# A change to a kernel

A Trainium2 kernel in raw Bass. Each change is traced through the code before it is run; then its result is given, and at the end why.

## The inputs

From the reference program:

~~~python
kernel_name = 'mk_seq_postln_d1_jaxref_r8_41af75'
~~~

The reference program's inputs, by name, type and shape:

~~~text
L0_attn_hidden_states: float32 [8, 512, 128]
L0_attn_W_in: float32 [512, 128]
L0_attn_conv_w: float32 [256, 4]
L0_attn_conv_b: float32 [256]
L0_attn_log_dt: float32 [256]
L0_attn_log_A_real: float32 [256, 8]
L0_attn_A_imag: float32 [256, 8]
L0_attn_C_re: float32 [256, 8]
L0_attn_C_im: float32 [256, 8]
L0_attn_D: float32 [256]
L0_attn_W_out: float32 [128, 256]
L0_ffn_gate_w: float32 [8, 128]
L0_ffn_gate_b: float32 [8]
L0_ffn_expert_bias: float32 [8]
L0_ffn_w1: float32 [8, 128, 512]
L0_ffn_b1: float32 [8, 512]
L0_ffn_w2: float32 [8, 512, 128]
L0_ffn_b2: float32 [8, 128]
~~~

## The kernel

This version passes the check below. Parts that the changes do not touch are left out, as marked.

~~~python
import math
from contextlib import ExitStack
import numpy as np
import concourse.bass as bass
from concourse import mybir
F32 = mybir.dt.float32
I32 = mybir.dt.int32
U32 = mybir.dt.uint32
ALU = mybir.AluOpType
ACT = mybir.ActivationFunctionType
AX = mybir.AxisListType
P = 128
BATCH, SEQ, DM = 8, 512, 128
CHAN, STATES, TAPS = 256, 8, 4
EXPERTS, DFF = 8, 512
TOKENS = BATCH * SEQ
CHUNK = P
CHUNKS = SEQ // CHUNK
TILES = TOKENS // P
PAIRS = TILES // 2
GH = 8
STRIPS, STRIP = 4, 32
PAIR = GH // STRIPS
GROUPS = CHAN // GH
LAGS = CHUNKS - 1
SCOLS = LAGS * BATCH
KLEN = CHUNK + 1
KROW = 2 * CHUNK
BLOCKS = TILES + EXPERTS - 1
# ... lines 30 to 34 left out
FILLS = (5, 5, 5, 4)
KINDS = EXPERTS + 1
# ... lines 37 to 43 left out
ROW = DM + 4
TOKEN_COL = DM
NO_TOKEN = 1 << 17
FCH = DFF // P
EPS = 1e-5
MAGIC = float(1.5 * 2 ** 23)
# ... lines 50 to 59 stand in the diff
FIRST = 2 * GH
EARLY = 14
UP_BANKS, SLOT_BANKS, DOWN_BANKS = (0, 1, 4, 5), (2, 3), (6, 7)
AHEAD = 2
HT_LEAD, F1_LEAD = 3, 2
ROWS_RING, OUT_RING, STAGE_RING, DEEP = 12, 12, 4, 4
X1_RING = 8
assert EARLY_BLOCKS == ROWS_RING and BLOCKS == 3 * ROWS_RING + 3
def wait_past(engine, semaphore, count):
    if not isinstance(count, int) or count > 0:
        engine.wait_ge(semaphore, count)
def wait_apart(engine, semaphore, count):
    if not isinstance(count, int) or count > 0:
        engine.wait_ge(semaphore, count)
# ... lines 74 to 82 stand in the diff
    with ctx:
        def sb(name, shape, dt=F32):
            return ctx.enter_context(nc.sbuf_tensor(name, shape, dt))
        def sem(name):
# ... lines 87 to 99 stand in the diff
        Ctab = CR[:, :].rearrange("p (g j) -> p g j", g=GROUPS)
# ... lines 101 to 106 stand in the diff
        decay = RE[:, 0:3 * 2048].rearrange("p (m c) -> p m c", m=LAGS)
        XT = sb("XT", [P, A_BATCH, XPAD + SEQ])
        Win = sb("Win", [P, 2 * CHAN])
# ... lines 110 to 116 stand in the diff
        prm = EN[:, 2816:2976].rearrange("p (i g) -> p i g", i=5)
        sm = EN[:, 2048:2816].rearrange("p (i g) -> p i g", i=24)
        smt = EN[:, 3584:3584 + 2 * GROUPS].rearrange("p (i g) -> p i g", i=2)
        quarter = sb("quarter", [P, 1])
        tau = sb("tau", [P, LAGS])
        jrow = EN[:, 2976:2976 + KLEN]
        phase = sb("phase", [P, 1])
# ... lines 124 to 134 stand in the diff
        Wo = Wx[:, :, :].rearrange("p t c -> p (t c)")[:, 0:2 * (DM + EXPERTS)].rearrange("p (j c) -> p j c", j=2)
        gwT = sb("gwT", [P, EXPERTS])
        gbias = sb("gbias", [P, 3, EXPERTS])
        XG = EN[:, 2816:3328].rearrange("p (k h t) -> p k h t", k=2, h=GH)
        YT = EN[:, 3328:3840].rearrange("p (k c) -> p k c", k=2)
        GT = RW[:, 0:2048].rearrange("p (s k c) -> p s k c", s=2, k=4)
# ... lines 141 to 146 left out
        ssq = sb("ssq", [P, 2, 4])
        sd = sb("sd", [P, 2, 4])
        rs = sb("rs", [P, 2, 4])
        LG = EN[:, 3712:3744].rearrange("p (k e) -> p k e", k=4)
        first = EN[:, 3744:3776].rearrange("p (k e) -> p k e", k=4)
        top = EN[:, 3776:3784].rearrange("p (i k) -> p i k", i=2)
        def late(at, shape, dt=F32):
# ... lines 154 to 159 left out
        brow = EN[:, 2200:2200 + BLOCKS + 1]
        row_steps = EN[:, 2240:2240 + (BLOCKS + 1) * KINDS].rearrange("p (b e) -> p b e", e=KINDS)
        back = EN[:, 2608:2608 + KINDS]
        base = EN[:, 2624:2624 + KINDS]
# ... lines 164 to 183 left out
        WS = stage_home[:, 0:STAGE_RING * DFF].rearrange("p (s c) -> p s c", s=STAGE_RING)
        HT = stage_home[:, 2048:2048 + DEEP * DFF].rearrange("p (s c) -> p s c", s=DEEP)
# ... lines 186 to 201 left out
        s_gwp = sem("gate_weights_centred")
        s_gw = sem("gate_weights_copied")
# ... lines 204 to 210 left out
        s_const = sem("constants_ready")
        s_pstep = sem("pool_step")
# ... lines 213 to 230 left out
        s_sel = sem("selectors_ready")
        s_kp = sem("kernel_rows_summed")
        s_kx = sem("kernel_rows_ready")
        s_kd = sem("kernel_rows_stored")
# ... lines 235 to 237 left out
        s_zlast = sem("last_gates_projected")
        s_silu = sem("silu_table_loaded")
# ... lines 240 to 247 stand in the diff
        s_bw = sem("state_turns_step")
        s_bs = sem("state_sines_ready")
        s_ba = sem("state_turns_absolute")
        s_be = sem("state_decay_ready")
        s_t = [sem(f"toeplitz_loaded{k}") for k in range(T_SLOTS)]
        s_bc = sem("group_tables_ready")
        s_s = sem("states_summed")
        s_v = sem("states_ready")
        s_y = sem("group_done")
        s_yc = sem("mixer_output_copied")
# ... lines 258 to 268 left out
        s_fill = sem("slots_emptied")
# ... lines 270 to 300 left out
        LOG_DT, LOG_A, A_IM, C_RE, C_IM = range(5)
# ... lines 302 to 330 left out
        def _(sp):
# ... lines 332 to 352 left out
            for b in range(A_BATCH, BATCH):
                turns = FILLS[b - A_BATCH]
                sp.wait_ge(s_a, (b - A_BATCH) * 2 + 2)
                load_batch(sp, b)
                sp.dma_start(rows_of[:, filled:filled + turns, :],
# ... lines 358 to 379 stand in the diff
            for n in range(QUADS - A_BATCH):
                sp.wait_ge(s_o, n * 4 + 4)
                load_batch(sp, n)
            last_row = EMPTY_ROW
            def load_slots(n, row):
# ... lines 385 to 388 left out
                sp.dma_start(XS[:, slot, :], slots_dram[bass.ds(row, P), :]).then_inc(s_xs[slot], 16)
# ... lines 390 to 400 left out
            for g in range(4, BLOCKS, 4):
                if g == EARLY_BLOCKS:
                    sp.wait_ge(s_be2, 2)
                    sp.wait_ge(s_first, 2)
                    for n in range(EARLY_QUADS, QUADS):
                        sp.wait_ge(s_sc[(n + A_BATCH) % BATCH], 64)
                rows = table_values(sp, first_row, g, last_row)
                experts = table_values(sp, bexp, g, EXPERTS - 1)
                for k in range(min(4, BLOCKS - g)):
                    load_slots(g + k, rows[k])
                    stage_weights(sp, g + k, experts[k])
            for k in range(OUT_RING):
                sp.wait_ge(s_out[k], 16 * ((BLOCKS - 1 - k) // OUT_RING + 1))
# ... lines 414 to 424 stand in the diff
            nc.gpsimd.memset(empties.rearrange("p (n c) -> p n c", c=ROW)[:, :, TOKEN_COL].bitcast(U32), NO_TOKEN)\
              .then_inc(s_empty, 1)
            nc.gpsimd.affine_select(out=mask16[:, :], in_=mask16[:, :], compare_op=ALU.is_ge, fill=0.0, base=0,
                                    pattern=[[-STRIP // 2, 2], [-STRIP, STRIPS], [-STATES, PAIR]], channel_multiplier=1).then_inc(s_pstep, 1)
            pool.wait_ge(s_pstep, 3)
            nc.gpsimd.affine_select(out=mask16[:, :], in_=mask16[:, :], compare_op=ALU.is_ge, fill=0.0, base=STATES - 1,
                                    pattern=[[STRIP // 2, 2], [STRIP, STRIPS], [STATES, PAIR]], channel_multiplier=-1).then_inc(s_pstep, 1)
            pool.wait_ge(s_pstep, 4)
            nc.gpsimd.tensor_tensor(mask8[:, :], mask16[:, 0:GH], mask16[:, GH:2 * GH], ALU.add).then_inc(s_const, 1)
            nc.gpsimd.memset(Sel, 0.0).then_inc(s_sel0, 1)
            nc.gpsimd.memset(Kx[:, :, :], 0.0).then_inc(s_const, 1)
            nc.gpsimd.memset(ident[:, :], 1.0)
            nc.gpsimd.memset(epscol[:, :], EPS)
            nc.gpsimd.memset(quarter[:, :], QUARTER).then_inc(s_pstep, 1)
            pool.wait_ge(s_pstep, 5)
            nc.gpsimd.affine_select(out=ident[:, :], in_=ident[:, :], compare_op=ALU.is_equal, fill=0.0, base=0,
                                    pattern=[[-1, P]], channel_multiplier=1).then_inc(s_const, 1)
            def group_tables(r, k):
# ... lines 443 to 453 stand in the diff
            def up_or_down(view, first_up, step_up, first_down, step_down):
                pairs = view.rearrange("p (q r) -> p r q", r=2)
                for r, at, step in ((0, first_up, step_up), (1, first_down, step_down)):
                    nc.gpsimd.iota(pairs[:, r, :], [[step, EXPERTS // 2]], base=at, channel_multiplier=0,
                                   allow_small_or_imprecise_dtypes=True)
            up_or_down(ebase, 0, REGION, 1 - REGION, -REGION)
            up_or_down(free_row, 0, REGION, 1 - REGION, -REGION)
            up_or_down(base[:, 0:EXPERTS], 0, REGION, REGION - P, REGION)
            up_or_down(back[:, 0:EXPERTS], -P, 0, P, 0)
            nc.gpsimd.memset(base[:, EXPERTS:], float(EMPTY_ROW))
            nc.gpsimd.memset(back[:, EXPERTS:], 0.0)
            nc.gpsimd.memset(row_steps[:, :, EXPERTS:], 0.0)
            for r, step in ((0, P), (1, -P)):
# ... lines 467 to 473 stand in the diff
            for k in range(2):
                group_tables(0, k)
            with pool.Fori(1, GROUPS // 2) as r:
# ... lines 477 to 479 left out
            def apart(columns):
                pauses[0] += 1
                nc.gpsimd.memset(pause[:, 0:columns], 0.0).then_inc(s_pause, 1)
# ... lines 483 to 491 left out
            def store(n):
# ... lines 493 to 496 left out
                pool.indirect_dma_start(
                    out_rows, bass.IndirectOffsetOnAxis(XS[:, n % ROWS_RING, TOKEN_COL:TOKEN_COL + 1].bitcast(U32), 0),
                    F[:, slot, :], None, bounds_check=TOKENS - 1, oob_is_err=False).then_inc(s_out[slot], 16)
            nc.gpsimd.memset(before, 0.0).then_inc(s_cconst, 1)
# ... lines 501 to 507 stand in the diff
            nc.gpsimd.memset(carry.rearrange("p (e k) -> p e k", e=EXPERTS)[:, :, 0], 0.0).then_inc(s_oc, 1)
            nc.gpsimd.memset(cnt[:, 5, EXPERTS:], 0.0)
            nc.gpsimd.memset(cnt[:, 1, EXPERTS:], MANY)
            nc.gpsimd.memset(x1_tokens[:, :, TOKEN_COL + 1:], 0.0)
            nc.gpsimd.iota(x1_tokens[:, :, TOKEN_COL].bitcast(U32), [[P, TILES]], base=0, channel_multiplier=1)\
# ... lines 513 to 526 left out
            for n in range(BLOCKS):
                store(n)
        @block.scalar
        def _(act):
            act.dma_start(Win[:, :], w_in_t).then_inc(s_win, 16)
# ... lines 532 to 538 stand in the diff
            act.wait_ge(s_ang, 1)
            nc.scalar.activation(smt[:, :, :], smt[:, :, :], ACT.Sin, scale=TWO_PI).then_inc(s_sin1, 1)
            def c_decay(groups):
                for g in groups:
                    last = nc.scalar.activation(Ctab[:, g, :], jrow[:, :], ACT.Exp, scale=sm[:, AR, g:g + 1])
                last.then_inc(s_ce, 1)
# ... lines 545 to 547 left out
            nc.scalar.activation(sm[:, PHI, :], sm[:, RAT, :], ACT.Arctan).then_inc(s_atan, 1)
            nc.scalar.activation(sm[:, T4, :], sm[:, T3, :], ACT.Sqrt).then_inc(s_hyp, 1)
# ... lines 550 to 572 left out
            def c_sines(half):
                part = turnsC[:, half * 16:half * 16 + 16, :].rearrange("p g j -> p (g j)")
                act.wait_ge(s_ct, half + 1)
                nc.scalar.activation(part, part, ACT.Sin, scale=TWO_PI).then_inc(s_cs, 1)
            def c_turns(half):
                act.wait_ge(s_phi, 1)
                for g in range(half * 16, half * 16 + 16):
                    last = nc.scalar.activation(turnsC[:, g, :], jrow[:, :], ACT.Identity, scale=sm[:, TURNS, g:g + 1],
# ... lines 581 to 606 left out
            keep_z(3, 1)
            act.wait_ge(s_bw, LAGS * 6)
# ... lines 609 to 628 stand in the diff
            act.wait_ge(s_xb, PAIRS)
            group_input(0, 1)
            act.wait_ge(s_silu, 1)
            act.wait_ge(s_z, PAIRS)
            def gate_silu(r):
                part = Z[:, bass.ds(r * 2 * GH, 2 * GH), :].rearrange("p c t -> p (c t)")
# ... lines 635 to 644 stand in the diff
            for k in range(2):
                group_product(GROUPS // 2 - 1, k)
            def copy_gated(s):
                at = quad_of(s, 0)
                if at:
                    n, slot, batch = at
                    wait_past(act, s_o, n * 4 - 4)
                    for j in range(2 if n else 1):
                        act.wait_ge(s_tp, n * 4 + (j * 2 + 2))
                        nc.scalar.activation(GT[:, slot, j * 2:j * 2 + 2, :].rearrange("p k c -> p (k c)"), bank[j],
                                             ACT.Copy).then_inc(s_gt, 1)
# ... lines 656 to 721 left out
        def _(dve):
            steps = [0]
            def done(instruction):
                steps[0] += 1
                instruction.then_inc(s_vstep, 1)
                dve.wait_ge(s_vstep, steps[0])
            tt = nc.vector.tensor_tensor
            ts = nc.vector.tensor_scalar
            stt = nc.vector.scalar_tensor_tensor
# ... lines 731 to 738 stand in the diff
            done(stt(v(AI), v(DT), TURN, prm[:, A_IM, :], ALU.mult, ALU.mult))
            nc.vector.tensor_copy(v(TURNS), v(AI)).then_inc(s_dec, 2)
            done(ts(smt[:, 1, :], v(AI), 0.5, None, ALU.mult))
            done(nc.vector.tensor_copy(smt[:, 0, :], v(AI)))
            done(ts(sm[:, T1:T1 + 2, :], smt[:, :, :], MAGIC, MAGIC, ALU.add, ALU.subtract))
            tt(smt[:, :, :], smt[:, :, :], sm[:, T1:T1 + 2, :], ALU.subtract).then_inc(s_ang, 1)
            dve.wait_ge(s_win, 16)
            dve.wait_ge(s_cwb, 2)
            for j in range(2):
                tt(Wx[:, j * 2:j * 2 + 2, :], Win[:, 0:CHAN].unsqueeze(1).to_broadcast([P, 2, CHAN]),
                   bank[6 + j][:, :].rearrange("p (t c) -> p t c", t=2), ALU.mult).then_inc(s_wx, 1)
# ... lines 750 to 756 left out
            def state_turns(i, step):
                lag = tau[:, LAG_ORDER[i] - 1:LAG_ORDER[i]]
                for half in range(2):
                    row = turns_row[:, half * 1024:half * 1024 + 1024].rearrange("p (s q) -> p s q", s=2)
                    part = Btab[:, LAG_ORDER[i] - 1, half * 2:half * 2 + 2, :, :, :].rearrange("p s r n g -> p s r (n g)")
                    cosine, sine = part[:, :, 0, :], part[:, :, 1, :]
                    if step:
                        dve.wait_ge(s_bw, i * 6 + ((step - 1) * 2 + half + 1))
                    if step == 0:
                        ts(cosine, row, lag, MAGIC, ALU.mult, ALU.add).then_inc(s_bw, 1)
                    elif step == 1:
                        ts(cosine, cosine, MAGIC, None, ALU.subtract).then_inc(s_bw, 1)
                    elif step == 2:
                        stt(sine, row, lag, cosine, ALU.mult, ALU.subtract).then_inc(s_bw, 1)
                    else:
                        stt(cosine, sine, -1.0, sine, ALU.mult, ALU.max).then_inc(s_bt, 1)
            dve.wait_ge(s_cb, 16)
# ... lines 774 to 779 stand in the diff
            done(nc.vector.reciprocal(v(T2), v(T1)))
            done(stt(v(EM1), v(TH), 2.0, v(T2), ALU.mult, ALU.mult))
            done(ts(v(ER), v(EM1), 1.0, None, ALU.add))
            dve.wait_ge(s_sin1, 1)
            done(stt(v(CM1), smt[:, 1, :], -2.0, smt[:, 1, :], ALU.mult, ALU.mult))
# ... lines 785 to 827 left out
            dve.wait_ge(s_const, 1)
            ts(v(PHI), v(PHI), phase[:, :], None, ALU.add).then_inc(s_phi, 1)
# ... lines 830 to 838 stand in the diff
                part, whole = turnsC[:, half * 16:half * 16 + 16, :], wholeC
                done(ts(whole, part, MAGIC, MAGIC, ALU.add, ALU.subtract))
                tt(part, part, whole, ALU.subtract).then_inc(s_ct, 1)
            def c_table(half):
                part = slice(half * 16, half * 16 + 16)
                dve.wait_ge(s_ce, 2)
                dve.wait_ge(s_cs, half + 1)
                tt(Ctab[:, part, :], Ctab[:, part, :], turnsC[:, part, :], ALU.mult).then_inc(s_c, 1)
# ... lines 847 to 873 left out
            bias(3, 0)
            dve.wait_ge(s_const, 2)
# ... lines 876 to 885 stand in the diff
            for at, signal in ((slice(0, FIRST), s_xfirst), (slice(FIRST, CHAN), s_xb)):
                tt(x_pairs[:, at, 1, :, BATCH - 1:].rearrange("p c j b -> p j (c b)"),
                   bank[X_BANKS[3]][:, :].rearrange("p (j c) -> p j c", j=2)[:, :, at],
                   cbias[:, at].unsqueeze(1).to_broadcast([P, 2, at.stop - at.start]), ALU.add).then_inc(signal, 1)
# ... lines 890 to 927 stand in the diff
                if at:
                    n, slot, batch = at
                    dve.wait_ge(s_sd, n + 1)
                    nc.vector.reciprocal(rs[:, slot, :], sd[:, slot, :]).then_inc(s_rs, 1)
# ... lines 932 to 983 left out
            def kinds_of(at, end):
                count = end - at
                shape = [P, count, KINDS]
# ... lines 987 to 998 left out
            def experts_of_blocks(at, end):
                count, each_kind, each_block, over, under, rows = kinds_of(at, end)
# ... lines 1001 to 1007 left out
            def rows_of_kinds(at, end):
                count, each_kind, each_block, over, under, rows = kinds_of(at, end)
                tt(c(4), c(4) if at else c(3), back, ALU.mult)
                done(tt(under, under, over, ALU.subtract))
                done(tt(c(4), c(4), base, ALU.add))
            def rows_of_blocks(at, end):
                count, each_kind, each_block, over, under, rows = kinds_of(at, end)
                done(tt(rows, row_steps[:, 0:count, :], each_kind(c(4)), ALU.add))
                done(tt(rows, rows, under, ALU.mult))
# ... lines 1017 to 1023 stand in the diff
            nc.vector.memset(rs[:, 0, :], 1.0).then_inc(s_f1, F1_LEAD)
            dve.wait_ge(s_f1, F1_LEAD)
            ts(full_from[:, 0, :], ebase, 1.0 / P, 0.5 - 0.5 / P, ALU.mult, ALU.add)
            done(ts(full_from[:, 1, :], ebase, 1.0 / P, 0.5 - 0.5 / P - (P - 1.0) / P, ALU.mult, ALU.add))
            dve.wait_ge(s_tp, 4)
            nc.vector.tensor_copy(GT[:, 0, 2:4, :].rearrange("p k c -> p (k c)"), bank[1]).then_inc(s_gt, 1)
# ... lines 1030 to 1046 left out
            def scales_of(n):
                last = min(n + 1, BLOCKS - 1)
                part = slice(n % DEEP, last % DEEP + 1)
# ... lines 1050 to 1092 left out
        def _(pe):
# ... lines 1094 to 1098 left out
            def project(i, k):
# ... lines 1100 to 1107 left out
                def project_x(j):
                    chunk = k % 2 * 2 + j
                    for tap in range(TAPS):
                        at = chunk * CHUNK + tap
                        last = mm(bank[X_BANKS[k]][:, j * CHAN:(j + 1) * CHAN], XT[:, slot, at:at + CHUNK], Wx[:, tap, :],
# ... lines 1113 to 1116 left out
                if n < PAIRS - 1:
                    for j in range(2):
                        last = project_x(j)
                        if n >= 2:
                            last = project_z(j)
# ... lines 1122 to 1132 left out
            for j in range(2):
                mm(bank[6 + j][:, :], one_row[:, :], cw_row[:, j * 512:j * 512 + 512], start=True, stop=True).then_inc(s_cwb, 1)
# ... lines 1135 to 1140 left out
            pe.wait_ge(s_pad, 1)
            steps = [(i, k) for i in range(4) for k in range(4)]
# ... lines 1143 to 1218 stand in the diff
                    n, slot, batch = at
                    for k in range(4):
                        wait_past(pe, s_gt, n * 2 + (k // 2 - 1))
                        for j in range(2):
                            at = (k % 2) * 256 + j * P
                            last = nc.tensor.transpose(bank[k // 2][:, at:at + P], X[:, j * P:j * P + P, batch + k * BATCH],
                                                       ident[:, :])
                        last.then_inc(s_tp, 1)
            def output_projection(s):
                at = quad_of(s, 1)
                if at:
# ... lines 1230 to 1234 left out
                    for k in range(4):
# ... lines 1236 to 1238 left out
                        for j in range(2):
                            last = mm(projected(slot, k), GT[:, slot, k, j * P:j * P + P], Wo[:, j, :], start=False,
                                      stop=(j == 1))
                        last.then_inc(s_o, 1)
            def count(s):
# ... lines 1244 to 1316 left out
def kernel(**inputs):
# ... lines 1318 to 1322 left out
    def by_group(x):
        return x.reshape((GH, GROUPS) + x.shape[1:]).swapaxes(0, 1).reshape(x.shape)
# ... lines 1325 to 1329 left out
    laid = {
        "hidden_t": hidden.transpose(2, 0, 1),
        "w_in_t": _np.concatenate([by_group(w_in[:CHAN]), by_group(w_in[CHAN:])]).T,
        "conv_w": by_group(a["L0_attn_conv_w"]).T,
        "conv_b": by_group(a["L0_attn_conv_b"])[None],
# ... lines 1335 to 1341 stand in the diff
        "expert_bias": a["L0_ffn_expert_bias"][None],
        "w1": a["L0_ffn_w1"],
        "b1": a["L0_ffn_b1"].reshape(EXPERTS, FCH, P).transpose(2, 0, 1).reshape(P, EXPERTS * FCH),
        "w2": a["L0_ffn_w2"].reshape(EXPERTS, FCH, P, DM).transpose(2, 0, 1, 3).reshape(P, EXPERTS * FCH * DM),
        "b2": a["L0_ffn_b2"].reshape(1, EXPERTS * DM),
# ... lines 1347 to 1352 left out
        args.append(nc.dram_tensor(name, x.shape, _mybir.dt.from_np(x.dtype), kind="ExternalInput").ap())
# ... lines 1354 to 1357 left out
~~~

## The check

Each version is built for the chip and then run in the instruction-level simulator with its race detector on. The run must end, and the outputs must be finite and agree with the reference within bounds. A version can fail by a data race, a semaphore race, a deadlock, NaN or inf, wrong values, a read of memory that it has not written, or a refusal by the build. The simulator fills memory that was never written with NaN and refuses most reads of bytes that still belong to an earlier tile.

## Change 1, to the kernel above

~~~diff
--- before.py
+++ after.py
@@ -50,10 +50,13 @@
 TWO_PI = 6.2831850
 QUARTER = float(math.pi / 2)
 TURN = float(1.0 / (2.0 * math.pi))
-T_SLOTS = 8
+T_SLOTS = 4
+T_HOMES = (1, 3, 0, 2)
+POOL_LAGS = 2
+HALF = P // 2
 LAG_ORDER = (3, 1, 2)
 X_BANKS, Z_BANKS = (4, 5, 0, 1), (2, 3, 6, 7)
-LEAD = 3
+PRODUCT_BANKS, TURNED_BANKS, STATE_BANKS = (4, 0), (2, 3), (6, 7)
 WARMING = 3
 A_BATCH = 4
 XPAD = TAPS - 1
@@ -74,9 +77,10 @@
         engine.nop(nofuse=True)
 def build(nc, hidden_t, w_in_t, conv_w, conv_b, states, d_skip, w_out, gate_w_t,
           gate_b, expert_bias, w1, b1, w2, b2, out):
-    kext = nc.dram_tensor("kernel_rows", [CHAN, KROW], F32).ap()
+    kext = nc.dram_tensor("kernel_rows", [P, KROW, 2], F32).ap()
     rows_dram = nc.dram_tensor("decay_and_turns", [2, P * GROUPS], F32).ap()
-    toeplitz = bass.AP(kext.tensor, 0, [[1, P], [KROW, CHAN], [1, CHUNK]])
+    def toeplitz(pair, first, columns):
+        return bass.AP(kext.tensor, pair * GH * KROW * 2 + first * 2, [[2, HALF], [KROW * 2, GH], [1, 2 * columns]])
     slots_dram = nc.dram_tensor("dispatched_rows", [SLOT_ROWS, ROW], F32).ap()
     out_rows = out.rearrange("b l d -> (b l) d")
     ctx = ExitStack()
@@ -87,13 +91,13 @@
             return ctx.enter_context(nc.semaphore(name))
         banks = ctx.enter_context(nc.psum_tensor("banks", [P, 8 * 512], F32))
         bank = [banks[:, i * 512:(i + 1) * 512] for i in range(8)]
-        def backwards(i, at, count):
-            return bass.AP(banks[:, :].tensor, i * 512 + at, [[8 * 512, P], [CHUNK, count], [-1, CHUNK]])
+        def both_backwards(k):
+            return bass.AP(banks[:, :].tensor, PRODUCT_BANKS[k] * 512 + CHUNK - 1, [[8 * 512, P], [512, 2], [-1, CHUNK]])
         X = sb("X", [P, CHAN, TILES])
         Z = sb("Z", [P, CHAN, TILES])
         BR = sb("BR", [P, 3 * 4096])
         CR = sb("CR", [P, GROUPS * KLEN])
-        TR = sb("TR", [P, T_SLOTS * GH * CHUNK])
+        TR = sb("TR", [P, T_SLOTS * GH * 2 * CHUNK])
         RE = sb("RE", [P, 4096 + 3840])
         RW, EN = RE[:, 0:4096], RE[:, 4096:]
         Btab = BR[:, :].rearrange("p (m s r n g) -> p m s r n g", m=3, s=STRIPS, r=2, g=GROUPS)
@@ -101,6 +105,7 @@
         turnsC = BR[:, 0:GROUPS * KLEN].rearrange("p (g j) -> p g j", g=GROUPS)
         wholeC = BR[:, GROUPS * KLEN:GROUPS * KLEN + 16 * KLEN].rearrange("p (g j) -> p g j", g=16)
         Tring = TR[:, :].rearrange("p (s h u) -> p s h u", s=T_SLOTS, h=GH)
+        Tpairs = TR[:, :].rearrange("p (s h u j) -> p s h u j", s=T_SLOTS, h=GH, j=2)
         Sel = TR[:, 0:1024].rearrange("p (g c) -> p g c", g=GROUPS)
         decay_row = RW[:, 0:2048]
         turns_row = RW[:, 2048:4096]
@@ -110,7 +115,7 @@
         Wx = sb("Wx", [P, TAPS, CHAN])
         cbias = sb("cbias", [P, CHAN])
         BC = Wx[:, :, :].rearrange("p t c -> p (t c)").rearrange("p (k m c) -> p k m c", k=2, m=4)
-        V = Win[:, 0:2 * GH * SCOLS].rearrange("p (k h c) -> p k h c", k=2, h=GH)
+        V = Win[:, 0:2 * PAIR * TILES].rearrange("p (k h c) -> p k h c", k=2, h=PAIR)
         empties = TR[:, 1024:1024 + FILL_ROWS * ROW]
         cw_row = TR[0:1, 5120:5120 + TAPS * CHAN]
         one_row = TR[0:1, 6144:6144 + P]
@@ -124,11 +129,12 @@
         epscol = sb("epscol", [P, 1])
         mask16 = sb("mask16", [P, 2 * GH])
         mask8 = sb("mask8", [P, GH])
-        Kx = TR[:, 4096:4096 + 2 * KROW].rearrange("p (j c) -> p j c", j=2)
+        maskp = sb("maskp", [P, PAIR])
+        Kx = TR[:, 4096:4096 + 2 * KROW].rearrange("p (c j) -> p c j", j=2)
         dskip = sb("dskip", [P, 2])
         ident = sb("ident", [P, P])
         LATE = 2048 + 384
-        before = Win[:, 2 * GH * SCOLS:]
+        before = Win[:, 3 * P:]
         ones = EN[:, 2048:2176]
         w_out_d = cbias[:, :]
         centre = sb("centre", [P, DM + EXPERTS])
@@ -240,8 +246,9 @@
         s_xg = sem("group_input_ready")
         s_tm = sem("toeplitz_multiplied")
         s_yt = sem("product_copied")
-        s_yt0 = sem("first_product_zeroed")
-        s_cc = sem("output_table_ready")
+        s_ap = sem("states_applied")
+        s_tz = sem("toeplitz_zeroed")
+        s_bl = sem("last_lag_table_ready")
         s_zs = sem("gates_ready")
         s_z = sem("z_ready")
         s_bt = sem("state_turns_ready")
@@ -358,22 +365,21 @@
                              empties.unsqueeze(1).to_broadcast([P, turns, FILL_ROWS * ROW])).then_inc(s_fill, 16)
                 filled += turns
             sp.wait_ge(s_kx, 3)
-            sp.dma_start(kext.rearrange("(j p) c -> p j c", p=P), Kx[:, :, :]).then_inc(s_kd, 16)
+            sp.dma_start(kext, Kx[:, :, :]).then_inc(s_kd, 16)
             sp.wait_ge(s_kd, 16)
             sp.wait_ge(s_fill, 16 * len(FILLS))
-            def load_toeplitz(r, k):
-                group = r * T_SLOTS + k
-                if not isinstance(r, int):
-                    sp.wait_ge(s_tm, group - (T_SLOTS - 1))
-                sp.dma_start(Tring[:, k, :, :], toeplitz[:, bass.ds(group * GH, GH), :]).then_inc(s_t[k], 16)
-            for k in range(T_SLOTS):
-                load_toeplitz(0, k)
+            def load_toeplitz(pair):
+                slot, home = pair % T_SLOTS, T_HOMES[pair % T_SLOTS]
+                wait_past(sp, s_tm, (pair - T_SLOTS) * 2 + 2)
+                sp.dma_start(Tring[0:HALF, home, :, :], toeplitz(pair, 0, CHUNK)).then_inc(s_t[slot], 16)
+                sp.dma_start(Tring[HALF:, home, :, 0:CHUNK], toeplitz(pair, HALF, HALF)).then_inc(s_t[slot], 16)
+            for pair in range(T_SLOTS):
+                load_toeplitz(pair)
             sp.wait_ge(s_xb, PAIRS)
             sp.dma_start(w_out_d, w_out).then_inc(s_wo, 16)
-            with sp.Fori(1, GROUPS // T_SLOTS) as r:
-                for k in range(T_SLOTS):
-                    load_toeplitz(r, k)
-            sp.wait_ge(s_y, GROUPS + 1)
+            for pair in range(T_SLOTS, GROUPS // 2):
+                load_toeplitz(pair)
+            sp.wait_ge(s_y, GROUPS)
             sp.dma_start(B1, b1).then_inc(s_b1, 16)
             sp.dma_start(W2.rearrange("p e q -> p (e q)"), w2).then_inc(s_ew, 16)
             sp.dma_start(B2.rearrange("p e d -> p (e d)"), b2.to_broadcast([P, EXPERTS * DM])).then_inc(s_ew, 16)
@@ -414,11 +420,10 @@
         @block.gpsimd
         def _(pool):
             nc.gpsimd.memset(XT[:, :, 0:XPAD], 0.0).then_inc(s_pad, 1)
-            nc.gpsimd.iota(jrow[:, :], [[1, KLEN]], base=0, channel_multiplier=0, allow_small_or_imprecise_dtypes=True)
+            nc.gpsimd.iota(jrow[:, :], [[-1, KLEN]], base=CHUNK, channel_multiplier=0, allow_small_or_imprecise_dtypes=True)
             nc.gpsimd.iota(tau[:, :], [[CHUNK, LAGS]], base=CHUNK - 1, channel_multiplier=-1,
                            allow_small_or_imprecise_dtypes=True)\
               .then_inc(s_pad, 1)
-            nc.gpsimd.memset(YT[:, 1, 64:], 0.0).then_inc(s_yt0, 1)
             nc.gpsimd.memset(mask16[:, :], 1.0).then_inc(s_pstep, 1)
             nc.gpsimd.memset(empties, 0.0).then_inc(s_pstep, 1)
             pool.wait_ge(s_pstep, 2)
@@ -443,11 +448,18 @@
                 g = r * 2 + k
                 wait_apart(pool, s_s, g - 1)
                 one = bass.ds(g, 1)
-                falls = decay.rearrange("p m (s n g) -> p (m s) n g", s=STRIPS, g=GROUPS)[:, :, :, one].rearrange("p m n g -> p m (n g)")
+                falls = decay[:, 0:POOL_LAGS, :].rearrange("p m (s n g) -> p (m s) n g", s=STRIPS, g=GROUPS)[:, :, :, one]\
+                             .rearrange("p m n g -> p m (n g)")
                 nc.gpsimd.tensor_tensor(
-                    BC[:, k, 0:LAGS, :].rearrange("p m (s r n) -> p (m s) r n", s=STRIPS, r=2),
-                    Btab[:, :, :, :, :, one].rearrange("p m s r n g -> p (m s) r (n g)"),
-                    falls.unsqueeze(2).to_broadcast([P, LAGS * STRIPS, 2, PAIR * STATES]), ALU.mult).then_inc(s_bc, 1)
+                    BC[:, k, 0:POOL_LAGS, :].rearrange("p m (s r n) -> p (m s) r n", s=STRIPS, r=2),
+                    Btab[:, 0:POOL_LAGS, :, :, :, one].rearrange("p m s r n g -> p (m s) r (n g)"),
+                    falls.unsqueeze(2).to_broadcast([P, POOL_LAGS * STRIPS, 2, PAIR * STATES]), ALU.mult).then_inc(s_bc, 1)
+            def zero_corner(home):
+                nc.gpsimd.memset(Tring[HALF:, home, :, CHUNK:], 0.0).then_inc(s_tz, 1)
+            pool.wait_ge(s_const, 3)
+            for slot in range(2):
+                zero_corner(T_HOMES[slot])
+            pool.wait_ge(s_tz, 2)
             pool.wait_ge(s_c, 2)
             nc.gpsimd.memset(ones, 1.0)
             nc.gpsimd.iota(erow, [[-1, EXPERTS]], base=EXPERTS, channel_multiplier=0, allow_small_or_imprecise_dtypes=True)
@@ -467,7 +479,14 @@
                 nc.gpsimd.iota(row_steps[:, :, 0:EXPERTS].rearrange("p b (q r) -> p r b q", r=2)[:, r, :, :],
                                [[step, BLOCKS + 1], [0, EXPERTS // 2]], base=0, channel_multiplier=0,
                                allow_small_or_imprecise_dtypes=True)
-            nc.gpsimd.iota(brow, [[1, BLOCKS + 1]], base=0, channel_multiplier=0, allow_small_or_imprecise_dtypes=True)
+            nc.gpsimd.iota(brow, [[1, BLOCKS + 1]], base=0, channel_multiplier=0, allow_small_or_imprecise_dtypes=True)\
+              .then_inc(s_pstep, 1)
+            pool.wait_ge(s_pstep, 6)
+            pool.wait_ge(s_kd, 16)
+            pool.wait_ge(s_fill, 16 * len(FILLS))
+            for slot in range(2, T_SLOTS):
+                zero_corner(T_HOMES[slot])
+            pool.wait_ge(s_tz, T_SLOTS)
             pool.wait_ge(s_a, PAIRS)
             pool.wait_ge(s_bs, LAGS * 2)
             pool.wait_ge(s_be, LAGS)
@@ -501,7 +520,7 @@
             pool.wait_ge(s_cconst, 1)
             nc.gpsimd.affine_select(out=before, in_=before, compare_op=ALU.is_gt, fill=-1.0, base=0, pattern=[[1, P]],
                                     channel_multiplier=-1).then_inc(s_cconst, 1)
-            pool.wait_ge(s_yc, GROUPS + LEAD)
+            pool.wait_ge(s_yc, GROUPS)
             nc.gpsimd.memset(OH[:, :, :, 4], 0.0)
             nc.gpsimd.memset(carry, 1.0).then_inc(s_oc, 1)
             pool.wait_ge(s_oc, 1)
@@ -532,7 +551,7 @@
             for b in range(2):
                 load_batch(act, b)
             act.wait_ge(s_params, 16)
-            nc.scalar.activation(sm[:, DT, :], prm[:, LOG_DT, :], ACT.Exp).then_inc(s_yt, LEAD)
+            nc.scalar.activation(sm[:, DT, :], prm[:, LOG_DT, :], ACT.Exp)
             nc.scalar.activation(sm[:, EA, :], prm[:, LOG_A, :], ACT.Exp).then_inc(s_exp1, 1)
             act.wait_ge(s_dec, 1)
             nc.scalar.activation(sm[:, TH, :], sm[:, AR, :], ACT.Tanh, scale=0.5).then_inc(s_tanh, 1)
@@ -609,20 +628,17 @@
             for lag in (1, 0):
                 state_decay(lag)
             nc.scalar.activation(ssq[:, 0, 0:1], epscol[:, :], ACT.Silu).then_inc(s_silu, 1)
-            nc.scalar.activation(ssq[:, 1, 0:1], epscol[:, :], ACT.Copy).then_inc(s_cc, LEAD)
             keep_z(3, 2)
             def group_input(r, k):
                 g = r * 2 + k
-                wait_past(act, s_s, g - 1)
+                wait_past(act, s_tm, g - 1)
                 nc.scalar.activation(XG[:, k, :, :], X[:, bass.ds(g * GH, GH), :], ACT.Silu).then_inc(s_xg, 1)
             def group_product(r, k):
                 g = r * 2 + k
-                wait_past(act, s_y, g)
-                nc.scalar.activation(BC[:, k, LAGS, :], Ctab[:, bass.ds(g, 1), 1:KLEN].rearrange("p g j -> p (g j)"),
-                                     ACT.Copy).then_inc(s_cc, 1)
-                act.wait_ge(s_tm, g + 1)
-                later_first = backwards(k, CHUNK - 1, 2)
-                nc.scalar.activation(YT[:, k, :].rearrange("p (j u) -> p j u", j=2), later_first, ACT.Copy).then_inc(s_yt, 1)
+                act.wait_ge(s_ap, g + 1)
+                wait_past(act, s_y, g - 1)
+                nc.scalar.activation(YT[:, k, :].rearrange("p (j u) -> p j u", j=2), both_backwards(k), ACT.Copy)\
+                  .then_inc(s_yt, 1)
             act.wait_ge(s_xfirst, 1)
             group_input(0, 0)
             keep_z(3, 3)
@@ -635,10 +651,11 @@
                 nc.scalar.activation(part, part, ACT.Silu).then_inc(s_zs, 1)
             def groups_and_gate(r):
                 for k in range(2):
+                    group_input(r + 1, k)
                     group_product(r, k)
-                    group_input(r + 1, k)
                 gate_silu(r + 1)
             gate_silu(0)
+            act.wait_ge(s_s, 1)
             groups_and_gate(0)
             with act.Fori(1, GROUPS // 2 - 1) as r:
                 groups_and_gate(r)
@@ -731,8 +748,6 @@
             v = lambda i: sm[:, i, :]
             nc.vector.memset(Wx[:, 0, :], 0.0).then_inc(s_warm, 1)
             nc.vector.memset(one_row[:, :], 1.0).then_inc(s_one, 1)
-            nc.vector.memset(rs[:, 0, :], 1.0).then_inc(s_v, LEAD)
-            nc.vector.memset(rs[:, 1, :], 1.0).then_inc(s_yc, LEAD)
             dve.wait_ge(s_exp1, 1)
             dve.wait_ge(s_params, 16)
             done(stt(v(AR), v(DT), -1.0, v(EA), ALU.mult, ALU.mult))
@@ -774,6 +789,7 @@
             dve.wait_ge(s_const, 1)
             done(nc.vector.tensor_reduce(phase[:, :], mask16[:, GH:2 * GH], AX.X, ALU.add))
             done(ts(phase[:, :], phase[:, :], 0.25, 0.25, ALU.mult, ALU.add))
+            done(nc.vector.tensor_reduce(maskp[:, :], mask8[:, :].rearrange("p (s h) -> p h s", h=PAIR), AX.X, ALU.add))
             dve.wait_ge(s_ang, 1)
             dve.wait_ge(s_tanh, 1)
             done(ts(v(T1), v(TH), -1.0, 1.0, ALU.mult, ALU.add))
@@ -830,9 +846,13 @@
             dve.wait_ge(s_hyp, 1)
             done(tt(v(AMP), v(T4), v(DEN), ALU.mult))
             dve.wait_ge(s_sel0, 1)
-            at = bass.AP(TR[:, :].tensor, 0, [[T_SLOTS * GH * CHUNK, P], [4 * 32, GROUPS // 4], [32 + GH, 4], [1, GH]])
-            tt(at, v(AMP).rearrange("p (a b) -> p a b", b=4).unsqueeze(3).to_broadcast([P, GROUPS // 4, 4, GH]),
-               mask16[:, 0:GH].unsqueeze(1).unsqueeze(1).to_broadcast([P, GROUPS // 4, 4, GH]), ALU.mult).then_inc(s_sel, 1)
+            amplitudes = v(AMP).rearrange("p (a b j) -> p a b j", b=4, j=2)
+            shape = [P, GROUPS // 8, 4, GH]
+            for j in range(2):
+                at = bass.AP(TR[:, :].tensor, j * STRIP, [[T_SLOTS * GH * 2 * CHUNK, P], [8 * STRIP, GROUPS // 8],
+                                                          [2 * STRIP + GH, 4], [1, GH]])
+                tt(at, amplitudes[:, :, :, j].unsqueeze(3).to_broadcast(shape),
+                   mask16[:, 0:GH].unsqueeze(1).unsqueeze(1).to_broadcast(shape), ALU.mult).then_inc(s_sel, 1)
             def c_fraction(half):
                 dve.wait_ge(s_cl, half + 1)
                 wait_past(dve, s_ct, half)
@@ -876,10 +896,9 @@
             dve.wait_ge(s_late, 64)
             dve.wait_ge(s_kp, 1)
             for j in range(2):
-                nc.vector.tensor_copy(Kx[:, j:j + 1, 0:CHUNK], backwards(j, CHUNK - 1, 1))\
-                  .then_inc(s_kx, 1)
+                nc.vector.tensor_copy(Kx[:, 0:CHUNK, j], bank[j][:, 0:CHUNK]).then_inc(s_kx, 1)
             dve.wait_ge(s_kx, 2)
-            tt(Kx[:, :, CHUNK - 1], Kx[:, :, CHUNK - 1], dskip[:, :], ALU.add).then_inc(s_kx, 1)
+            tt(Kx[:, CHUNK - 1, :], Kx[:, CHUNK - 1, :], dskip[:, :], ALU.add).then_inc(s_kx, 1)
             for k in range(1, 3):
                 bias(3, k)
             dve.wait_ge(s_a, PAIRS)
@@ -890,38 +909,57 @@
             def states(r, k):
                 g = r * 2 + k
                 dve.wait_ge(s_s, g + 1)
-                wait_past(dve, s_y, g)
-                shape = [P, STRIPS, PAIR, SCOLS]
-                stt(V[:, k, :, :].rearrange("p (s h) c -> p s h c", s=STRIPS),
-                    bank[6 + k][:, 0:PAIR * SCOLS].rearrange("p (h c) -> p h c", h=PAIR).unsqueeze(1).to_broadcast(shape),
-                    sm[:, AMP, bass.ds(g, 1)],
-                    mask8[:, :].rearrange("p (s h) -> p s h", s=STRIPS).unsqueeze(3).to_broadcast(shape), ALU.mult, ALU.mult)\
+                wait_past(dve, s_ap, g - 1)
+                stt(V[:, k, :, BATCH:], bank[STATE_BANKS[k]][:, 0:PAIR * SCOLS].rearrange("p (h c) -> p h c", h=PAIR),
+                    sm[:, AMP, bass.ds(g, 1)], maskp[:, :].unsqueeze(2).to_broadcast([P, PAIR, SCOLS]), ALU.mult, ALU.mult)\
                     .then_inc(s_v, 1)
+            def last_lag(r, k):
+                g = r * 2 + k
+                wait_past(dve, s_s, g - 1)
+                one = bass.ds(g, 1)
+                falls = decay[:, POOL_LAGS, :].rearrange("p (s n g) -> p s n g", s=STRIPS, g=GROUPS)[:, :, :, one]\
+                             .rearrange("p s n g -> p s (n g)")
+                tt(BC[:, k, POOL_LAGS, :].rearrange("p (s r n) -> p s r n", s=STRIPS, r=2),
+                   Btab[:, POOL_LAGS, :, :, :, one].rearrange("p s r n g -> p s r (n g)"),
+                   falls.unsqueeze(2).to_broadcast([P, STRIPS, 2, PAIR * STATES]), ALU.mult).then_inc(s_bl, 1)
             def output(r, k):
                 g = r * 2 + k
                 group = X[:, bass.ds(g * GH, GH), :]
                 gates = Z[:, bass.ds(g * GH, GH), :].rearrange("p h t -> p (h t)").rearrange("p (t h) -> p h t", h=GH)
                 dve.wait_ge(s_zs, r + 1)
-                dve.wait_ge(s_y, g + 2)
-                tt(group, bank[4 + k][:, 0:GH * TILES].rearrange("p (h t) -> p h t", h=GH), gates, ALU.mult).then_inc(s_yc, 1)
+                dve.wait_ge(s_y, g + 1)
+                tt(group, bank[TURNED_BANKS[k]][:, 0:GH * TILES].rearrange("p (h t) -> p h t", h=GH), gates, ALU.mult).then_inc(s_yc, 1)
+            dve.wait_ge(s_bs, LAGS * 2)
+            dve.wait_ge(s_be, LAGS)
+            for k in range(2):
+                last_lag(0, k)
             dve.wait_ge(s_a, PAIRS)
             dve.wait_ge(s_const, 3)
             dve.wait_ge(s_late, 64)
             ts(centre[:, 0:DM], ident[:, :], 1.0 / DM, None, ALU.subtract).then_inc(s_ctr, 1)
             tt(gbias[:, 2, :], gbias[:, 0, :], gbias[:, 1, :], ALU.add).then_inc(s_ctr, 1)
+            nc.vector.memset(V[:, :, :, 0:BATCH], 0.0)
+            def group_turn(r, k, tables):
+                states(r, k)
+                if tables:
+                    last_lag(r + 1, k)
+                if k:
+                    output(r, 0)
+                else:
+                    output(r - 1, 1)
             states(0, 0)
-            states(0, 1)
-            output(0, 0)
-            with dve.Fori(1, GROUPS // 2) as r:
-                states(r, 0)
-                output(r - 1, 1)
-                states(r, 1)
-                output(r, 0)
+            last_lag(1, 0)
+            group_turn(0, 1, True)
+            with dve.Fori(1, GROUPS // 2 - 1) as r:
+                for k in range(2):
+                    group_turn(r, k, True)
+            for k in range(2):
+                group_turn(GROUPS // 2 - 1, k, False)
             dve.wait_ge(s_gwp, 1)
-            nc.vector.tensor_copy(centre[:, DM:], bank[2][:, 0:EXPERTS]).then_inc(s_gw, 1)
+            nc.vector.tensor_copy(centre[:, DM:], bank[6][:, 0:EXPERTS]).then_inc(s_gw, 1)
             output(GROUPS // 2 - 1, 1)
             dve.wait_ge(s_wop, 1)
-            nc.vector.tensor_copy(Wo.rearrange("p j c -> p (j c)"), bank[3][:, 0:2 * (DM + EXPERTS)])\
+            nc.vector.tensor_copy(Wo.rearrange("p j c -> p (j c)"), bank[7][:, 0:2 * (DM + EXPERTS)])\
               .then_inc(s_wox, 1)
             def scale(s):
                 at = quad_of(s, 1)
@@ -1017,7 +1055,7 @@
                 done(nc.vector.tensor_reduce(bstart[:, 0:count], rows, AX.X, ALU.add))
                 nc.vector.tensor_copy(first_row[:, at:end], bstart[:, 0:count]).then_inc(s_first, 1)
                 dve.wait_ge(s_first, 2 if at else 1)
-            dve.wait_ge(s_yc, GROUPS + LEAD)
+            dve.wait_ge(s_yc, GROUPS)
             dve.wait_ge(s_cconst, 2)
             dve.wait_ge(s_oc, 2)
             dve.wait_ge(s_rconst, 1)
@@ -1143,76 +1181,83 @@
             for i, k in steps[:13]:
                 project(i, k)
             pe.wait_ge(s_xb, 12)
-            pe.wait_ge(s_sel, 1)
+            pe.wait_ge(s_sel, 2)
             pe.wait_ge(s_c, 2)
             for q in range(4):
                 for strip in range(4):
                     for half in range(2):
-                        g = half * 16 + strip * 4 + q
-                        last = mm(bank[half][strip * 32:strip * 32 + 32, 0:CHUNK], Sel[:, g, :], Ctab[:, g, 0:CHUNK],
+                        g = (strip * 4 + q) * 2 + half
+                        last = mm(bank[half][strip * 32:strip * 32 + 32, 0:CHUNK], Sel[:, g, :], Ctab[:, g, 1:KLEN],
                                   start=(q == 0), stop=(q == 3))
             last.then_inc(s_kp, 1)
             for i, k in steps[13:]:
                 project(i, k)
-            def sum_states(r, k):
-                g = r * T_SLOTS + k
-                s = bank[6 + k % 2]
-                xg = XG[:, k % 2, :, :]
-                out_s = s[:, 0:PAIR * SCOLS].rearrange("p (h c) -> p h c", h=PAIR)
+            def sum_states(g):
+                k = g % 2
+                xg = XG[:, k, :, :]
+                out_s = bank[STATE_BANKS[k]][:, 0:PAIR * SCOLS].rearrange("p (h c) -> p h c", h=PAIR)
                 pe.wait_ge(s_xg, g + 1)
                 pe.wait_ge(s_bc, g + 1)
-                pe.wait_ge(s_v, g + (LEAD - 1))
+                pe.wait_ge(s_bl, g + 1)
+                wait_past(pe, s_v, g - 1)
                 for lag in range(LAGS):
                     cols = SCOLS - lag * BATCH
                     for strip in range(STRIPS):
                         at = slice(strip * STRIP, (strip + 1) * STRIP)
-                        last = mm(out_s[at, :, lag * BATCH:], BC[:, k % 2, lag, at],
+                        last = mm(out_s[at, :, lag * BATCH:], BC[:, k, lag, at],
                                   xg[:, strip * PAIR:(strip + 1) * PAIR, 0:cols], start=(lag == 0), stop=(lag == LAGS - 1))
                 last.then_inc(s_s, 1)
-            def convolve(r, k):
-                g = r * T_SLOTS + k
-                yt = bank[k % 2]
-                xg = XG[:, k % 2, :, :]
+            def product_of(k, h):
+                part = h % 4 * TILES
+                return bank[PRODUCT_BANKS[k] + h // 4][part:part + TILES, 0:CHUNK]
+            def convolve(g):
+                k, pair = g % 2, g // 2
+                slot = pair % T_SLOTS
                 pe.wait_ge(s_xg, g + 1)
-                pe.wait_ge(s_t[k], (r + 1) * 16)
-                pe.wait_ge(s_yt, g + (LEAD - 1))
+                if k == 0:
+                    pe.wait_ge(s_tz, min(pair, T_SLOTS - 1) + 1)
+                    pe.wait_ge(s_t[slot], (pair // T_SLOTS + 1) * 32)
+                wait_past(pe, s_yt, g - 1)
                 for h in range(GH):
-                    at, part = h // 4 * P, h % 4 * TILES
-                    last = mm(yt[part:part + TILES, at:at + P], xg[:, h, :], Tring[:, k, h, :], start=True, stop=True)
+                    last = mm(product_of(k, h), XG[:, k, h, :], Tpairs[:, T_HOMES[slot], h, :, k], start=True, stop=False)
                 last.then_inc(s_tm, 1)
-            def finish(r, k):
-                g, slot = r * T_SLOTS + k, k % 2
-                y = bank[4 + slot]
-                pe.wait_ge(s_yt, g + (LEAD + 1))
-                pe.wait_ge(s_yc, g + (LEAD - 1))
+            def apply_states(g):
+                k = g % 2
+                pe.wait_ge(s_v, g + 1)
+                for h in range(GH):
+                    at = slice(h // PAIR * STRIP, (h // PAIR + 1) * STRIP)
+                    last = mm(product_of(k, h), V[at, k, h % PAIR, :], Ctab[at, g, 0:CHUNK], start=False, stop=True)
+                last.then_inc(s_ap, 1)
+            def turn_back(g):
+                k = g % 2
+                pe.wait_ge(s_yt, g + 1)
+                wait_past(pe, s_yc, g - 1)
                 for j in range(2):
-                    mm(y[:, j * P:(j + 1) * P], YT[:, slot, j * P:(j + 1) * P], ident[:, :], start=(j == 0), stop=False,
-                       is_transpose=True)
-                pe.wait_ge(s_v, g + (LEAD + 1))
-                pe.wait_ge(s_cc, g + (LEAD + 1))
-                mm(y[:, 0:GH * TILES].rearrange("p (h t) -> p h t", h=GH)[:, :, BATCH:], BC[:, slot, LAGS, :],
-                   V[:, slot, :, :], start=False, stop=True).then_inc(s_y, 1)
+                    last = nc.tensor.transpose(bank[TURNED_BANKS[k]][:, j * P:(j + 1) * P], YT[:, k, j * P:(j + 1) * P], ident[:, :])
+                last.then_inc(s_y, 1)
             pe.wait_ge(s_xb, PAIRS - 1)
             pe.wait_ge(s_z, PAIRS - 1)
             pe.wait_ge(s_kx, 2)
             pe.wait_ge(s_const, 3)
-            pe.wait_ge(s_yt0, 1)
-            with pe.Fori(0, GROUPS // T_SLOTS) as r:
-                for k in range(T_SLOTS):
-                    convolve(r, k)
-                    sum_states(r, k)
-                    finish(r, k - 1)
+            convolve(0)
+            sum_states(0)
+            apply_states(0)
+            for g in range(1, GROUPS):
+                sum_states(g)
+                convolve(g)
+                turn_back(g - 1)
+                apply_states(g)
             pe.wait_ge(s_ctr, 2)
             pe.wait_ge(s_late, 64)
-            mm(bank[2][:, 0:EXPERTS], centre[:, 0:DM], gwT[:, :], start=True, stop=True).then_inc(s_gwp, 1)
-            finish(GROUPS // T_SLOTS - 1, T_SLOTS - 1)
+            mm(bank[6][:, 0:EXPERTS], centre[:, 0:DM], gwT[:, :], start=True, stop=True).then_inc(s_gwp, 1)
+            turn_back(GROUPS - 1)
             pe.wait_ge(s_gw, 1)
             pe.wait_ge(s_wo, 16)
             for j in range(2):
-                last = mm(bank[3][:, j * (DM + EXPERTS):(j + 1) * (DM + EXPERTS)], w_out_d[:, j * P:j * P + P], centre[:, :],
+                last = mm(bank[7][:, j * (DM + EXPERTS):(j + 1) * (DM + EXPERTS)], w_out_d[:, j * P:j * P + P], centre[:, :],
                           start=True, stop=True)
             last.then_inc(s_wop, 1)
-            pe.wait_ge(s_yc, GROUPS + LEAD)
+            pe.wait_ge(s_yc, GROUPS)
             def transpose_gated(s):
                 at = quad_of(s, 0)
                 if at:
@@ -1335,7 +1380,7 @@
         "states": _np.stack([by_state(x) for x in (
             _np.broadcast_to(a["L0_attn_log_dt"][:, None], (CHAN, STATES)), a["L0_attn_log_A_real"],
             a["L0_attn_A_imag"], a["L0_attn_C_re"], a["L0_attn_C_im"])], axis=1),
-        "d_skip": by_group(a["L0_attn_D"]).reshape(2, P).T,
+        "d_skip": by_group(a["L0_attn_D"]).reshape(GROUPS // 2, 2, GH).transpose(0, 2, 1).reshape(P, 2),
         "w_out": by_group(a["L0_attn_W_out"].T).T,
         "gate_w_t": a["L0_ffn_gate_w"].T,
         "gate_b": a["L0_ffn_gate_b"][None],
~~~

### Trace

1. Hunks in order.
- Constants: `T_SLOTS` 4, `T_HOMES`, `POOL_LAGS`, `HALF`; banks `PRODUCT_BANKS` (4, 0), `TURNED_BANKS` (2, 3), `STATE_BANKS` (6, 7); `LEAD` removed.
- `kext` becomes [128, 256, 2]; `toeplitz(pair, first, columns)`; `both_backwards`.
- `TR` stays 8192 columns; `Tpairs`; `V` 128 columns; `maskp`; `Kx` interleaved; `before` at column 384.
- Semaphores: `s_ap`, `s_tz`, `s_bl` new; `s_yt0`, `s_cc` gone.
- SP: two DMAs per pair into `Tring`.
- Pool: `jrow` reversed; tables for two lags; `zero_corner`; `s_pstep` 6.
- ACT: primings removed; `group_input` waits on `s_tm`; `group_product` waits on `s_ap`.
- DVE: `maskp`, `Sel` layout, `Kx` copy, `states`, `last_lag`, `output`, banks 6 and 7.
- PE: kernel rows, `sum_states`, `convolve`, `apply_states`, `turn_back`.
- Host: `d_skip` layout.

2. `TR` homes, 2048 columns each. Home 0 holds `Sel` (0:1024) and the start of `empties`; home 2 holds `Kx` (4096:4608) and `cw_row` (partition 0); home 3 holds `one_row` at 6144 on partition 0. `zero_corner` writes partitions 64:128. Homes 1 and 3 are zeroed early, after `s_const` 3 only. Does `empties` reach into home 1? It ends at 1024 + `FILL_ROWS`·132. `FILL_ROWS` is in lines left out; 7 or fewer ends at 1948, 8 ends at 2080, still short of the first corner column 2048 + 128 = 2176. Homes 0 and 2 are zeroed after `s_kd` 16 and `s_fill` 64. `s_kd` follows `s_kx` 3, `s_kp`, hence PE's last `Sel` read. Ordered.

3. Toeplitz bounds and counts. Pair 15, first half: 15·8·512 + 63·2 + 7·512 + 255 = 65405, below 65536. Second DMA: offset +128, 128 values, into `Tring[HALF:, home, :, 0:CHUNK]`; the corner `CHUNK:` is disjoint. Each pair adds 32 to `s_t[slot]`; PE waits `(pair // T_SLOTS + 1) * 32`. Pair 4 waits `s_tm` 2, after `convolve(1)`, the last reader of pair 0; pair 15 waits 24. The refill follows PE's pass of the earlier wait. `s_tz`: PE waits 1, 2, 3, 4; pool itself waits 2 before the third increment. Single incrementer, each value one memset.

4. `XG` slot k. `group_input(g)` waits `s_tm` g−1, i.e. `convolve(g-2)` done. For g−2 ≥ 1 PE issues `sum_states(g-2)` before `convolve(g-2)`, and the Trainium skill, TensorE page, states matmuls end in program order. For g = 2, `sum_states(0)` comes after `convolve(0)`; `act.wait_ge(s_s, 1)` covers it.

5. Deadlock test. ACT trip 0: `group_input(2)` needs `s_tm` 1; `group_product(0)` needs `s_ap` 1; `group_input(3)` needs `s_tm` 2; `group_product(1)` needs `s_ap` 2. PE: `convolve(0)`, `sum_states(0)` (`s_bl` 1 from `last_lag(0, 0)`), `apply_states(0)` (`s_v` 1 from `states(0, 0)`), `sum_states(1)`, `convolve(1)`, `turn_back(0)` (`s_yt` 1, available), `apply_states(1)`. DVE: `states(1)` needs `s_s` 2, then `last_lag` g=3 needs `s_s` 2, `output(0)` needs `s_y` 1. Next `states(2)` needs `s_s` 3 and `s_ap` 1; PE's `sum_states(2)` needs `s_xg` 3, `s_bl` 3, both posted. `turn_back(2)` needs `s_yc` 1, posted by `output(0)`; `turn_back(3)` needs `s_yc` 2 from `output(1)`, issued after `states(2)` and before `states(3)`. No cycle. Totals: `s_bl` 32, `s_y` 32, `s_yc` 32, matching the new waits on `GROUPS`.

6. `V` and `BC`. `states(g)` overwrites after `s_ap` g−1; `last_lag(g)` after `s_s` g−1. The memset of `V[..., 0:BATCH]` carries no increment; PE reads it after `s_v` 1, posted by a later DVE instruction on the same strict FIFO queue. `maskp` is written under `done`. Was `Win` free? `dve.wait_ge(s_a, PAIRS)` precedes, but the z projections read `Win` too: `V` covers columns 0:128, the x half, read only by DVE for `Wx`. Warm-up reads are in lines left out.

7. PSUM engine conflicts. Products use banks 4,5 (k=0) and 0,1 (k=1). `convolve(g)` waits `s_yt` g−1, the ACT copy of g−2; ACT reads after `s_ap` g+1. First use: banks 4,5 and 0,1 were `X_BANKS`; PE waits `s_xb` 15 and `convolve` waits `s_xg`, which follows `s_xfirst`. `convolve(1)` writes banks 0,1 while `X_BANKS[3]` = bank 1 is read by DVE until `s_xb` 16; `group_input(0, 1)` follows `act.wait_ge(s_xb, PAIRS)`, so `s_xg` 2 orders it. Banks 6,7 were `Z_BANKS[2:4]`: `keep_z(3, 3)` reads bank 7 before `group_input(0, 1)`, and `keep_z(3, 2)` precedes `group_input(0, 0)`. Tail: `mm(bank[6]...)` follows `apply_states(31)`, which waited `s_v` 32; both state banks are read out.

8. Accumulation bits. `convolve` h and h+4 write the same quadrant but different banks, so each `start=True` clears only its own bank × quadrant. `apply_states` accumulates with `start=False` onto the same 128 columns. Interleaved `sum_states` and `turn_back` use other banks.

9. Row tiles in `apply_states`. `at` is strip h // 2: h=0,1 rows 0:32, h=2,3 rows 32:64, all into the first bank; h=4,5 rows 64:96, h=6,7 rows 96:128 into the second. So two row tiles write one bank back to back, h=1 then h=2, with no wait. Output quadrants are h % 4: 0,1 against 2,3. The Trainium skill, PSUM page, quotes that different row tiles may not access one bank together, and measures the error for one bank × quadrant. Here the row tiles touch disjoint quadrants, bytes are disjoint. The preceding full-row `convolve(g)` hits the same quadrants, with `turn_back` or `sum_states` between, in another tiling mode. Start partitions 0/32/64/96 match for both operands. This remains the open risk.

10. Values. `jrow[j]` = 128 − j; `Ctab[:, g, 1:KLEN]` gives exponents 127..0, so `Kx[c]` is k(127 − c) without reversal, and `dskip` lands at k(0). `Sel` offset for g = 8a + 2b + j is 256a + 72b + 32j = 32g + 8b; PE's g has b = q; row 32·strip + 8q + h = 8·pair + h, matching `kext` and `d_skip`. Toeplitz p, u: k(127 − p − u), zero past 127; for p ≥ 64, u ≥ 64 the corner is zero. Column u is time 127 − u; `Ctab[u]` has exponent 128 − u = time + 1, as before. `maskp` sums the strips, and the strip slice restores the selection. `both_backwards` yields channel j·4 + h%4 in `YT`, transposed to (h t).

11. Weighing. No certain fault appears: counts balance, slots and banks are ordered, indices agree. Possible faults, in order met: early `zero_corner` against `empties` (unseen `FILL_ROWS`), the unsignalled `V` memset, the row-tile writes of `apply_states`. The riskiest new access is `apply_states` into `product_of(k, h)`; within one bank, `part = h % 4 * TILES` keeps different row tiles on different quadrants. The forecast is a pass, with a bank conflict as the main alternative.

Verdict before the run: it passes the check (chance of passing: 62 in 100).

### Result

The version passed the check. It also gave the right result on a Trainium2 chip.

## Why change 1 passed

A near version failed with a data race:

~~~text
RaceCondition: Serialization hazard (Pool instruction with Q7 core 4 writing SBUF partitions 64-79 then Pool instruction with Q7 core 0 writing SBUF partitions 64-79): the earlier instruction is Pool instruction #38 and engine Pool is only synchronized with Pool instructions through #22 when the current instruction issues; two Q7 cores both reading, or both writing, the same 16 SBUF partitions at the same time can corrupt data and hang the Pool engine (seen on trn2 hardware). Make the Pool engine wait for the earlier instruction's completion before it issues the current one.
Earlier instruction:
[cut]
~~~

From that version to this one (the hunks that bear on the fault; 7 others are left out):

~~~diff
--- before.py
+++ after.py
@@ -479,5 +480,7 @@
                                [[step, BLOCKS + 1], [0, EXPERTS // 2]], base=0, channel_multiplier=0,
                                allow_small_or_imprecise_dtypes=True)
-            nc.gpsimd.iota(brow, [[1, BLOCKS + 1]], base=0, channel_multiplier=0, allow_small_or_imprecise_dtypes=True)
+            nc.gpsimd.iota(brow, [[1, BLOCKS + 1]], base=0, channel_multiplier=0, allow_small_or_imprecise_dtypes=True)\
+              .then_inc(s_pstep, 1)
+            pool.wait_ge(s_pstep, 6)
             pool.wait_ge(s_kd, 16)
             pool.wait_ge(s_fill, 16 * len(FILLS))
~~~

The weakest place is `zero_corner`: `memset(Tring[HALF:, home, :, CHUNK:], 0.0)` covers partitions 64:128, among Pool instructions that cover all 128.

The message states the deciding rule: two Q7 cores must not write the same 16 partitions at once, so Pool must wait for the earlier instruction's completion. It names core 4 on partitions 64-79, then core 0 on 64-79. The pair is cut from the message. The later one is likely the `zero_corner` for slot 2, and #38 likely one of the unsignalled memsets and iotas ending at `brow`.

In the near version only `s_kd` and `s_fill`, both DMA semaphores, stood between the `brow` iota and that memset. This version adds `.then_inc(s_pstep, 1)` on the `brow` iota and `pool.wait_ge(s_pstep, 6)`. The earlier increments come from the `mask16` memset, the `empties` memset, two `affine_select`s and `quarter`, so 6 is reached only by `brow`.

The other three boundaries are closed too: `pool.wait_ge(s_const, 3)` precedes the first two corners, and `s_tz` 2 and `s_tz` `T_SLOTS` follow each batch.

The Trainium skill, GPSIMD Engine Reference, agrees that consecutive Pool instructions are no barrier between cores. On trn2 this has been seen to corrupt data and hang the engine, as the message says; no chip run of the near version is shown.

The trace in hindsight. Steps 3 to 5 and 10 carried the forecast, and their numbers recount correctly (65405, wait 24, `s_bl` 32).

The real risk was missed. Step 1 listed `s_pstep` 6, yet no step asked what it orders, and step 2 tested `zero_corner` only for byte overlap, not against its Pool neighbours.

Steps 2, 6 and 7 rested on left-out lines: `FILL_ROWS`, the readers of `Win`, `keep_z`.

All three doubts of step 11 stand in the passing code: the checker reported no race on `empties`, the unsignalled `V` memset or the row tiles of `apply_states`. The chip run gave right values; repeated chip runs for the row tiles are not shown.

To carry over. When a change adds a Pool instruction that starts at partition 64 among Pool instructions on all 128 partitions, check for a wait on a Pool completion semaphore or an explicit Pool drain both before and after it, even where the bytes are disjoint. Waits on DMA semaphores do not by themselves order Pool's own earlier instructions.
